# A change to a kernel

A Trainium2 kernel in raw Bass. Each change is traced through the code before it is run; then its result is given, and at the end why.

## The inputs

The reference program's inputs, by name, type and shape:

~~~text
L0_attn_x: float32 [4, 2048, 512]
L0_attn_ocr_context: float32 [4, 1024, 512]
L0_attn_Wq: float32 [512, 512]
L0_attn_bq: float32 [512]
L0_attn_Wk: float32 [512, 512]
L0_attn_bk: float32 [512]
L0_attn_Wv: float32 [512, 512]
L0_attn_bv: float32 [512]
L0_attn_Wo: float32 [512, 512]
L0_attn_bo: float32 [512]
L0_attn_ocr_bias: float32 [512]
L0_ffn_weight: float32 [512, 512]
L0_ffn_bias: float32 [512]
~~~

## The kernel

This version passes the check below. Parts that the changes do not touch are left out, as marked.

~~~python
import itertools
import math
from contextlib import ExitStack
import concourse.bass as bass
from concourse import mybir
F32 = mybir.dt.float32
F32R = mybir.dt.float32r
FP8 = mybir.dt.float8e4
ALU = mybir.AluOpType
ACT = mybir.ActivationFunctionType
AX = mybir.AxisListType
P = 128
D = 512
KB = D // P
B, S = 4, 2048
CH = 512
TT = CH // P
NCH = B * S // CH
QC = S // CH
HD = 32
HG = 4
NHG = D // (HG * HD)
NG = NHG * B
KT = S // P
SCALE = 1.0 / math.sqrt(HD)
BAND_R, BAND_V = 2, 0.1
EPS = 1e-5
FP6_MAX, QBLK, Q_EPS = 7.5, 32, 1e-30
NB = D // QBLK
GRID = 64.0
def at_least(eng, sem, value):
    if isinstance(value, int) and value <= 0:
        return
    eng.wait_ge(sem, value)
def f32(ap):
    return ap.bitcast(F32)
def build(nc, x, wq, wk, wv, wo, bq, bk, bv, bo, ocr_bias, ffn_w, ffn_b, out):
    x_ch = x.rearrange("(c t p) d -> c p t d", t=TT, p=P)
    out_ch = out.rearrange("(c t p) d -> c p t d", t=TT, p=P)
    def dram(name, shape):
        return nc.dram_tensor(name, shape, F32, kind="Internal").ap()
    q_hi_d, q_lo_d = dram("q_hi_d", (NHG * NCH, P, CH)), dram("q_lo_d", (NHG * NCH, P, CH))
    k_hi_d, k_lo_d = dram("k_hi_d", (NHG * NCH, P, CH)), dram("k_lo_d", (NHG * NCH, P, CH))
    v_d = dram("v_d", (NHG * NCH, TT, P, P))
    xb_d = dram("xb_d", (NCH, P, TT, D))
    wo_hi_d, wo_lo_d = dram("wo_hi_d", (P, KB, D)), dram("wo_lo_d", (P, KB, D))
    wd_hi_d, wd_lo_d = dram("wd_hi_d", (P, KB, D)), dram("wd_lo_d", (P, KB, D))
    o_hi_d, o_lo_d = dram("o_hi_d", (NHG * NCH, P, CH)), dram("o_lo_d", (NHG * NCH, P, CH))
    sum_d = dram("sum_d", (NHG * NCH, HG, CH))
    rec_d = dram("rec_d", (NHG * NCH, HG, CH))
    ctx = ExitStack()
    with ctx:
        def sem(name):
            return ctx.enter_context(nc.semaphore(name))
        ident = ctx.enter_context(nc.sbuf_tensor("ident", [P, P], F32))
        band_f = ctx.enter_context(nc.sbuf_tensor("band_f", [P, P + 2 * BAND_R], F32))
        project(nc, sem, ident, band_f, x_ch, wq, wk, wv, wo, bq, bk, bv, bo, ocr_bias, ffn_w,
                q_hi_d, q_lo_d, k_hi_d, k_lo_d, v_d, xb_d, wo_hi_d, wo_lo_d, wd_hi_d, wd_lo_d)
        attend(nc, sem, ident, band_f, q_hi_d, q_lo_d, k_hi_d, k_lo_d, v_d, o_hi_d, o_lo_d, sum_d, rec_d)
        finish(nc, sem, ident, ffn_b, xb_d, wo_hi_d, wo_lo_d, wd_hi_d, wd_lo_d, o_hi_d, o_lo_d, out_ch)
def blocks(ap):
    return ap.rearrange("p t (b k) -> p t b k", k=QBLK)
def ln_variance(nc, v, done, count, stats, mom):
    v.wait_ge(done, count)
    nc.vector.tensor_tensor(mom[:, 0, :], stats[:, :, 1], stats[:, :, 4], ALU.add).then_inc(done, 1)
    nc.vector.tensor_tensor(mom[:, 1, :], stats[:, :, 1], stats[:, :, 4], ALU.subtract).then_inc(done, 1)
    nc.vector.tensor_tensor(mom[:, 2, :], stats[:, :, 2], stats[:, :, 5], ALU.add).then_inc(done, 1)
    v.wait_ge(done, count + 3)
    nc.vector.tensor_scalar(mom[:, 0, :], mom[:, 0, :], 0.5, None, ALU.mult).then_inc(done, 1)
    nc.vector.tensor_tensor(mom[:, 1, :], mom[:, 1, :], mom[:, 1, :], ALU.mult).then_inc(done, 1)
    v.wait_ge(done, count + 5)
    nc.vector.scalar_tensor_tensor(out=mom[:, 3, :], in0=mom[:, 1, :], scalar=D / 4.0, in1=mom[:, 2, :],
                                   op0=ALU.mult, op1=ALU.add).then_inc(done, 1)
LN_STEPS = TT + 6
def project(nc, sem, ident, band_f, x_ch, wq, wk, wv, wo, bq, bk, bv, bo, ocr_bias, ffn_w,
# ... lines 76 to 88 left out
    NP = 3 * KB
    RING = 4
    ctx = ExitStack()
    with ctx:
        def sb(name, shape, dt=F32):
            return ctx.enter_context(nc.sbuf_tensor(name, shape, dt))
# ... lines 95 to 110 left out
        ps_t = ctx.enter_context(nc.psum_tensor("ps_t", [P, KB, CH], F32))
        ps_p = ctx.enter_context(nc.psum_tensor("ps_p", [P, RING, CH], F32))
        block = ctx.enter_context(nc.Block())
        @block.gpsimd
        def _(pool):
            nc.gpsimd.memset(ident[:], 0.0).then_inc(consts, 1)
            nc.gpsimd.memset(band_f[:], math.exp(BAND_V)).then_inc(consts, 1)
            nc.gpsimd.memset(eps[:], EPS).then_inc(consts, 1)
            pool.wait_ge(consts, 3)
            nc.gpsimd.affine_select(out=ident[:], in_=ident[:], compare_op=ALU.not_equal, fill=1.0, base=0,
                                    pattern=[[-1, P]], channel_multiplier=1).then_inc(consts, 1)
            nc.gpsimd.affine_select(out=band_f[:], in_=band_f[:], compare_op=ALU.is_ge, fill=1.0, base=0,
                                    pattern=[[1, P + 2 * BAND_R]], channel_multiplier=-1).then_inc(consts, 1)
            pool.wait_ge(consts, 5)
            nc.gpsimd.affine_select(out=band_f[:], in_=band_f[:], compare_op=ALU.is_ge, fill=1.0, base=2 * BAND_R,
                                    pattern=[[-1, P + 2 * BAND_R]], channel_multiplier=1).then_inc(consts, 1)
            def add_bias(c):
                pool.wait_ge(x_loaded, 16 * c + 16)
                at_least(pool, xb_out, 16 * c)
                nc.gpsimd.tensor_tensor(xb[:], xin[:], bo_row[:].unsqueeze(1).to_broadcast([P, TT, D]),
                                        ALU.add).then_inc(xb_ready, 1)
            pool.wait_ge(bo_loaded, 16)
            add_bias(0)
            add_bias(1)
            pool.wait_ge(wo_hi_done, 1)
            nc.gpsimd.tensor_tensor(wo_lo[:], wo_raw, f32(wo_hi[:]), ALU.subtract).then_inc(wo_split, 1)
            with pool.Fori(2, NCH) as c:
                add_bias(c)
# ... lines 139 to 201 left out
            def normalise(c):
                v.wait_ge(std_ready, c + 1)
                nc.vector.reciprocal(rstd[:], std[:]).then_inc(rstd_ready, 1)
                at_least(v, turned, KB * c)
                v.wait_ge(rstd_ready, c + 1)
                for t in range(TT):
                    nc.vector.tensor_scalar(xhat[:, t, :], xin[:, t, :], mom[:, 0, t:t + 1], rstd[:, t:t + 1],
                                            ALU.subtract, ALU.mult).then_inc(xhat_ready, 1)
# ... lines 210 to 270 left out
        def _(act):
            def std_of(c):
                act.wait_ge(ln_steps, LN_STEPS * c + LN_STEPS)
                nc.scalar.activation(std[:], mom[:, 3, :], ACT.Sqrt, bias=eps[:], scale=1.0 / D).then_inc(std_ready, 1)
            def split_w(n):
                act.wait_ge(w_loaded[n], 16)
                nc.scalar.activation(w_hi[:, n], w_raw[:, n], ACT.Copy).then_inc(w_hi_done, 1)
            def chunk(c, more, split_w=lambda n: None, first=False):
                split_w(0)
                for k in range(KB):
                    act.wait_ge(turned, KB * c + k + 1)
                    if k == 0:
                        at_least(act, proj_done, NP * c)
                    nc.scalar.activation(x_hi[:, k, :], ps_t[:, k, :], ACT.Copy).then_inc(xt_hi, 1)
                for n in range(2 * NHG):
                    if n in (1, 5):
                        split_w(n // 4 + 1)
                    if n == 3 and more:
                        std_of(c + 1)
                    act.wait_ge(proj_done, NP * c + n + 1)
                    at_least(act, part_out[n % RING], 64 * c + 32 * (n // RING))
                    nc.scalar.activation(s_hi[:, n % RING], ps_p[:, n % RING], ACT.Identity,
                                         bias=bias[:, n // NHG, n % NHG:n % NHG + 1]).then_inc(part_hi, 1)
                if first:
                    act.wait_ge(wo_loaded, 16)
                    nc.scalar.activation(wo_hi[:], wo_raw, ACT.Copy).then_inc(wo_hi_done, 1)
                    for k in range(KB):
                        act.wait_ge(wd_turned, k + 1)
                        nc.scalar.activation(wd_hi[:, k, :], ps_t[:, k, :], ACT.Copy).then_inc(wd_hi_done, 1)
            act.wait_ge(consts, 6)
            std_of(0)
            act.wait_ge(bias_ready, 1)
            chunk(0, True, split_w, True)
            with act.Fori(1, NCH - 1) as c:
                chunk(c, True)
            chunk(NCH - 1, False)
        @block.tensor
        def _(pe):
            def turn(c):
                pe.wait_ge(xhat_ready, TT * c + TT)
                if not isinstance(c, int):
                    pe.wait_ge(wd_lo_done, KB)
                for k in range(KB):
                    for t in range(TT):
                        last = nc.tensor.transpose(ps_t[:, k, t * P:(t + 1) * P], xhat[:, t, k * P:(k + 1) * P], ident[:])
                    last.then_inc(turned, 1)
            def turn_weights():
                pe.wait_ge(fw_quant, 5)
                for k in range(KB):
                    for t in range(TT):
                        last = nc.tensor.transpose(ps_t[:, k, t * P:(t + 1) * P], fw_d[:, t, k * P:(k + 1) * P], ident[:])
                    last.then_inc(wd_turned, 1)
            def products(c, n):
                if n % 4 == 0:
                    pe.wait_ge(w_split, n // 4 + 1)
                pe.wait_ge(bank_free, NP * c + n + 1)
                for k in range(KB):
                    if n == 0:
                        pe.wait_ge(xt_lo, KB * c + k + 1)
                    if n < 2 * NHG:
                        w, cols = n // NHG, slice(n % NHG * P, n % NHG * P + P)
                        terms = ((w_hi[:, w, k, cols], x_hi[:, k, :]), (w_hi[:, w, k, cols], x_lo[:, k, :]),
                                 (w_lo[:, w, k, cols], x_hi[:, k, :]))
                    else:
                        toks = slice(n % TT * P, n % TT * P + P)
                        terms = ((x_hi[:, k, toks], w_hi[:, 2, k, :]), (x_hi[:, k, toks], w_lo[:, 2, k, :]),
                                 (x_lo[:, k, toks], w_hi[:, 2, k, :]))
                    for j, (lhs, rhs) in enumerate(terms):
                        last = nc.tensor.matmul(ps_p[:, n % RING], lhs, rhs, start=(k == 0 and j == 0),
                                                stop=(k == KB - 1 and j == 2))
                last.then_inc(proj_done, 1)
            pe.wait_ge(consts, 6)
            turn(0)
            for n in range(NP):
                if n == 10:
                    turn_weights()
                products(0, n)
            with pe.Fori(1, NCH) as c:
                turn(c)
                for n in range(NP):
                    products(c, n)
def attend(nc, sem, ident, band_f, q_hi_d, q_lo_d, k_hi_d, k_lo_d, v_d, o_hi_d, o_lo_d, sum_d, rec_d):
    NU = NG * QC
    ST = NU * KT
    NM = ST // 2
    LEAD = 4
    ROWS = 3 * HD
    RING_S, RING_M = 3, 3
    MAXES = HG * TT * QC
    TURN_AFTER = 8
    SLOTS = 8
    PAIRS = KT // 2
    QUADS = PAIRS // 2
    SUM_LAG = 9
    PAIR_RING = 4
    NDEN = HG * CH // P
    q_loaded = [sem(f"q_loaded{i}") for i in range(QC)]
    k_loaded = [sem(f"k_loaded{i}") for i in range(QC)]
    v_loaded = [sem(f"v_loaded{i}") for i in range(QC)]
# ... lines 370 to 372 left out
    merged = [sem(f"merged{i}") for i in range(2)]
    pv_done, sum_done, o_copied, sum_copied, o_out, sum_out = (
        sem("pv_done"), sem("sum_done"), sem("o_copied"), sem("sum_copied"), sem("o_out"), sem("sum_out"))
    den_loaded, den_inverted, rec_out, rec_loaded = (
        sem("den_loaded"), sem("den_inverted"), sem("rec_out"), sem("rec_loaded"))
    o_scaled, o_hi_done, o_split = sem("o_scaled"), sem("o_hi_done"), sem("o_split")
    def near(s):
        u, kt = s // KT % QC, s % KT
        first, last = kt * P - BAND_R - u * CH, kt * P + P + BAND_R - u * CH
        a, b = max(first, 0), min(last, CH)
        return (a, b, a - first) if a < b else None
# ... lines 384 to 386 left out
    def turn_seq(unit):
        return MAXES * (unit + 1) + unit + (TURN_AFTER if unit < NU - 1 else 0)
    def max_at(s, m):
        at = HG * (s + KT + LEAD) + m
        return at // MAXES, at % MAXES
    ctx = ExitStack()
    with ctx:
        def sb(name, shape, dt=F32):
            return ctx.enter_context(nc.sbuf_tensor(name, shape, dt))
# ... lines 396 to 398 left out
        p_sb = sb("p_sb", [P, SLOTS, HG, CH])
        pair = sb("pair", [P, PAIR_RING, HG, CH])
        ones = sb("ones", [P, HD])
        o_lo, o_hi = sb("o_lo", [P, CH], F32R), sb("o_hi", [P, CH], F32R)
        o_st, sum_st, rec_b = f32(o_lo[:]), f32(o_hi[:]), f32(o_hi[:])
        den, rec = sb("den", [P, NDEN]), sb("rec", [P, NDEN])
        part_max = sb("part_max", [P, 2, HG * TT, QC])
        neg_max = sb("neg_max", [P, HG * TT])
        shift = sb("shift", [HG * TT, P], F32R)
        ps_s = ctx.enter_context(nc.psum_tensor("ps_s", [P, RING_S, CH], F32))
        ps_m = ctx.enter_context(nc.psum_tensor("ps_m", [P, RING_M, CH], F32))
        ps_o = ctx.enter_context(nc.psum_tensor("ps_o", [P, CH], F32))
        ps_d = ctx.enter_context(nc.psum_tensor("ps_d", [P, CH], F32))
        block = ctx.enter_context(nc.Block())
        @block.sync
        def _(sp):
            def load_q(g, u):
                for r, part in enumerate((q_hi_d, q_hi_d, q_lo_d)):
                    sp.dma_start(f32(q_st[r * HD:(r + 1) * HD, u]),
                                 part[QC * g + u].rearrange("(h d) t -> d h t", d=HD)).then_inc(q_loaded[u], 16)
            def load_k(g, u):
                for r, part in enumerate((k_hi_d, k_lo_d, k_hi_d)):
                    sp.dma_start(f32(k_st[r * HD:(r + 1) * HD, g % 2, u]),
                                 part[QC * g + u].rearrange("(h d) t -> d h t", d=HD)).then_inc(k_loaded[u], 16)
            def load_v(g, u):
                sp.dma_start(v_sb[:, u * TT:(u + 1) * TT, :],
                             v_d[QC * g + u].rearrange("t p d -> p t d")).then_inc(v_loaded[u], 16)
            def put_shift(unit):
                sp.wait_ge(max_taken, turn_seq(unit) + 1)
                sp.dma_start(f32(q_st[ROWS:ROWS + 1, unit % QC]).rearrange("o h (t q) -> o (h t) q", q=P),
                             f32(shift[:])).then_inc(shift_loaded, 16)
            def spread(unit_d):
                return unit_d.rearrange("h t -> (h t)").rearrange("(p n) -> p n", n=NDEN)
            def store_o(unit):
                sp.wait_ge(o_split, unit + 1)
                sp.dma_start(o_hi_d[unit], f32(o_hi[:])).then_inc(o_out, 16)
                sp.dma_start(o_lo_d[unit], f32(o_lo[:])).then_inc(o_out, 16)
            def store_sum(unit):
                sp.wait_ge(sum_copied, unit + 1)
                sp.dma_start(sum_d[unit], sum_st[::HD, :]).then_inc(sum_out, 16)
            def load_den(unit):
                sp.wait_ge(sum_out, 16 * (unit + 1))
                sp.dma_start(den[:], spread(sum_d[unit])).then_inc(den_loaded, 16)
            def store_rec(unit):
                sp.wait_ge(den_inverted, unit + 1)
                sp.dma_start(spread(rec_d[unit]), rec[:]).then_inc(rec_out, 16)
            def load_rec(unit):
                sp.wait_ge(rec_out, 16 * (unit + 1))
                sp.dma_start(rec_b, rec_d[unit].unsqueeze(1).to_broadcast([HG, HD, CH])).then_inc(rec_loaded, 16)
            for u in range(QC):
                load_q(0, u)
                load_k(0, u)
# ... lines 451 to 453 left out
            for unit in range(NU + 1):
                g, u = unit // QC, unit % QC
                for kt in range(KT):
                    s = KT * unit + kt
                    if unit > 0:
                        if kt == 7:
                            store_sum(unit - 1)
                        if kt == 8:
                            load_den(unit - 1)
                        if kt == 10:
                            store_rec(unit - 1)
                        if kt == 11:
                            load_rec(unit - 1)
                    if unit == NU:
                        continue
                    if 0 < g and u == 0 and kt == 3:
                        sp.wait_ge(pv_done, KT * unit)
                        load_v(g, QC - 1)
                    if g + 1 < NG:
# ... lines 473 to 475 left out
                        if kt in (5, 8) and u < 2:
                            sp.wait_ge(scored, HG * KT * QC * g)
                            load_k(g + 1, 2 * u + (kt == 8))
                        if u == QC - 1 and kt in (7, 11, 15):
                            n = (kt - 7) // 4
                            sp.wait_ge(pv_done, KT * unit + TT * (n + 1))
                            load_v(g + 1, n)
                    if 0 < g and u == 0 and kt == 1:
                        sp.wait_ge(scored, HG * (s - 1))
                        load_q(g, QC - 1)
                    if kt == KT - 2 and unit + 1 < NU:
                        put_shift(unit + 1)
                    if kt == KT - 1 and unit > 0:
                        store_o(unit - 1)
            store_o(NU - 1)
            sp.wait_ge(o_out, 32 * NU)
            sp.wait_ge(sum_out, 16 * NU)
            sp.wait_ge(rec_out, 16 * NU)
        @block.tensor
        def _(pe):
            def maximum(unit, j):
# ... lines 497 to 506 left out
            def turn(unit):
                seq = turn_seq(unit)
                pe.wait_ge(max_taken, seq - RING_M + 1)
                pe.wait_ge(max_row, unit + 1)
                nc.tensor.transpose(ps_m[0:HG * TT, seq % RING_M, 0:P], neg_max[:], ident[:]).then_inc(max_scored, 1)
            def ahead(unit, j):
                if unit < NU:
                    maximum(unit, j)
                if j == TURN_AFTER - 1 and unit <= NU:
                    turn(unit - 1)
            def score(s, h):
# ... lines 518 to 521 left out
                nc.tensor.matmul(ps_s[:, (HG * s + h) % RING_S, :],
                                 k_st[0:ROWS + 1, unit // QC % 2, kt // TT, h, kt % TT * P:(kt % TT + 1) * P],
                                 q_st[0:ROWS + 1, unit % QC, h, :], start=True, stop=True).then_inc(scored, 1)
            def weigh(s):
                unit, kt = s // KT, s % KT
                if kt == 0:
                    at_least(pe, o_copied, unit)
                if unit % QC == 0 and kt % TT == 0:
                    pe.wait_ge(v_loaded[kt // TT], 16 * (unit // QC + 1))
                pe.wait_ge(p_ready, HG * (s + 1))
                if near(s):
# ... lines 533 to 561 left out
        def _(act):
            def copy_o(unit):
                act.wait_ge(pv_done, KT * (unit + 1))
                at_least(act, o_out, 32 * unit)
                nc.scalar.activation(o_st, ps_o[:], ACT.Copy).then_inc(o_copied, 1)
            def copy_sum(unit):
                act.wait_ge(sum_done, QUADS * (unit + 1))
                at_least(act, o_out, 32 * unit)
                nc.scalar.activation(sum_st, ps_d[:], ACT.Copy).then_inc(sum_copied, 1)
            def o_high(unit):
                act.wait_ge(o_scaled, unit + 1)
                nc.scalar.activation(o_hi[:], o_st, ACT.Copy).then_inc(o_hi_done, 1)
            for s in range(ST):
                unit, kt = s // KT, s % KT
                if kt == 2 and unit > 0:
                    copy_o(unit - 1)
                if kt == 7 and unit > 0:
                    copy_sum(unit - 1)
                if kt == 14 and unit > 0:
                    o_high(unit - 1)
                if s >= SLOTS:
                    act.wait_ge(pv_done, s - SLOTS + 1)
                    act.wait_ge(paired, (s - SLOTS) // 2 + 1)
                for h in range(HG):
                    act.wait_ge(scored, HG * s + h + 1)
                    nc.scalar.activation(p_sb[:, s % SLOTS, h, :], ps_s[:, (HG * s + h) % RING_S, :], ACT.Exp,
                                         scale=SCALE).then_inc(p_ready, 1)
            copy_o(NU - 1)
            copy_sum(NU - 1)
            o_high(NU - 1)
        @block.vector
        def _(v):
            def take(unit, j):
                seq = max_seq(unit, j)
                n, col = j // (HG * TT), j % (HG * TT)
                v.wait_ge(max_scored, seq + 1)
                nc.vector.tensor_reduce(part_max[:, unit % 2, col, n:n + 1], ps_m[:, seq % RING_M, :], AX.X,
                                        ALU.max).then_inc(max_taken, 1)
            def rows(unit):
                v.wait_ge(max_taken, max_seq(unit, MAXES - 1) + 1)
                nc.vector.tensor_reduce(neg_max[:], part_max[:, unit % 2], AX.X, ALU.max, negate=True).then_inc(max_row, 1)
            def turn(unit):
                v.wait_ge(max_scored, turn_seq(unit) + 1)
                at_least(v, shift_loaded, 16 * unit)
                nc.vector.tensor_copy(shift[:], ps_m[0:HG * TT, turn_seq(unit) % RING_M, 0:P]).then_inc(max_taken, 1)
            def ahead(unit, j):
                if unit < NU:
                    take(unit, j)
                if j == 0 and unit <= NU:
                    rows(unit - 1)
                if j == TURN_AFTER - 1 and unit <= NU:
                    turn(unit - 1)
            def spread_band(s):
                if not near(s):
                    return
                q0, q1, f0 = near(s)
                v.wait_ge(p_ready, HG * (s + 1))
                view = p_sb[:, s % SLOTS, :, q0:q1]
                factor = band_f[:, f0:f0 + q1 - q0].unsqueeze(1).to_broadcast([P, HG, q1 - q0])
                nc.vector.tensor_tensor(view, view, factor, ALU.mult).then_inc(banded, 1)
            def invert(unit):
                v.wait_ge(den_loaded, 16 * (unit + 1))
                at_least(v, rec_out, 16 * unit)
                nc.vector.reciprocal(rec[:], den[:]).then_inc(den_inverted, 1)
            nc.vector.memset(ones[:], 1.0).then_inc(ones_set, 1)
            for j in range(MAXES):
                take(0, j)
            for j in range(HG * LEAD):
                ahead(1, j)
            for m in range(NM):
                if m > 0:
                    spread_band(2 * m - 1)
                for s in (2 * m, 2 * m + 1):
                    for h in range(HG):
                        ahead(*max_at(s, h))
                spread_band(2 * m)
                if m % PAIRS == 4 and m > PAIRS:
                    invert(m // PAIRS - 1)
            spread_band(2 * NM - 1)
            invert(NU - 1)
        @block.gpsimd
        def _(pool):
            def scale_o(unit):
                pool.wait_ge(o_copied, unit + 1)
                pool.wait_ge(rec_loaded, 16 * (unit + 1))
                nc.gpsimd.tensor_tensor(o_st, o_st, rec_b, ALU.mult).then_inc(o_scaled, 1)
            def o_low(unit):
                pool.wait_ge(o_hi_done, unit + 1)
                nc.gpsimd.tensor_tensor(o_lo[:], o_st, f32(o_hi[:]), ALU.subtract).then_inc(o_split, 1)
            for i in range(2):
                nc.gpsimd.memset(f32(k_st[ROWS:ROWS + 1, i]), 1.0).then_inc(ones_set, 1)
            for m in range(NM):
                s = 2 * m
                pool.wait_ge(p_ready, HG * (s + 2))
                if near(s) or near(s + 1):
                    pool.wait_ge(banded, bands_to[s + 1])
                at_least(pool, sum_done, (m - PAIR_RING) // 2 + 1)
                nc.gpsimd.tensor_tensor(pair[:, m % PAIR_RING], p_sb[:, s % SLOTS], p_sb[:, (s + 1) % SLOTS],
                                        ALU.add).then_inc(paired, 1)
                if m % 2 == 1:
                    pool.wait_ge(paired, m + 1)
                    pool.dma_start(pair[:, (m - 1) % PAIR_RING], pair[:, m % PAIR_RING],
                                   accum_op=ALU.add).then_inc(merged[m // 2 % 2], 16)
                if m % PAIRS == 5 and m > PAIRS:
                    scale_o(m // PAIRS - 1)
                if m % PAIRS == 6 and m > PAIRS:
                    o_low(m // PAIRS - 1)
            scale_o(NU - 1)
            o_low(NU - 1)
def finish(nc, sem, ident, ffn_b, xb_d, wo_hi_d, wo_lo_d, wd_hi_d, wd_lo_d, o_hi_d, o_lo_d, out_ch):
    wo_in, wd_in, o_in, xb_in, fb_in = (
        [sem(f"wo_in{i}") for i in range(2)], sem("wd_in"), [sem(f"o_in{i}") for i in range(2)],
        [sem(f"xb_in{i}") for i in range(2)], sem("fb_in"))
    fb_split, fb_ready, consts2 = sem("fb_split"), sem("fb_ready"), sem("consts2")
    out_projected, x1_ready, ln2_steps, std2_ready, rstd2_ready = (
        sem("out_projected"), sem("x1_ready"), sem("ln2_steps"), sem("std2_ready"), sem("rstd2_ready"))
    y_ready, quant, xd_ready, turned2, t_hi_done, t_lo_done = (
# ... lines 679 to 681 left out
    QS = TT + 3
    ctx = ExitStack()
    with ctx:
        def sb(name, shape, dt=F32):
            return ctx.enter_context(nc.sbuf_tensor(name, shape, dt))
        wo_hi, wo_lo = sb("wo_hi2", [P, KB, D], F32R), sb("wo_lo2", [P, KB, D], F32R)
        wd_hi, wd_lo = sb("wd_hi2", [P, KB, D], F32R), sb("wd_lo2", [P, KB, D], F32R)
        o_hi, o_lo = sb("o_hi2", [P, 2, NHG, CH], F32R), sb("o_lo2", [P, 2, NHG, CH], F32R)
        xb, x1 = sb("xb2", [P, 2, TT, D]), sb("x1", [P, 2, TT, D])
        y, y_q, xd = sb("y", [P, TT, D]), sb("y_q", [P, TT, D], FP8), sb("xd", [P, TT, D])
        t_hi, t_lo = sb("t_hi", [P, KB, CH], F32R), sb("t_lo", [P, KB, CH], F32R)
        res = sb("res", [P, 2, TT, D])
# ... lines 694 to 699 left out
        ps_t = ctx.enter_context(nc.psum_tensor("ps_t2", [P, KB, CH], F32))
        ps_r = ctx.enter_context(nc.psum_tensor("ps_r", [P, TT, CH], F32))
        block = ctx.enter_context(nc.Block())
        @block.sync
        def _(sp):
            def o_by_chunk(part_d, c):
                return part_d.rearrange("(g c) p t -> c p g t", g=NHG)[c]
            def load_o(c):
                at_least(sp, out_projected, TT * (c - 1))
                sp.dma_start(f32(o_hi[:, c % 2]), o_by_chunk(o_hi_d, c)).then_inc(o_in[c % 2], 16)
                sp.dma_start(f32(o_lo[:, c % 2]), o_by_chunk(o_lo_d, c)).then_inc(o_in[c % 2], 16)
            def load_xb(c):
                at_least(sp, x1_ready, TT * (c - 1))
                sp.dma_start(xb[:, c % 2], xb_d[c]).then_inc(xb_in[c % 2], 16)
            def store(c):
                sp.wait_ge(res_ready, TT * c + TT)
                sp.dma_start(out_ch[c], res[:, c % 2]).then_inc(out_done[c % 2], 16)
            sp.dma_start(f32(wo_hi[:]), wo_hi_d).then_inc(wo_in[0], 16)
            load_o(0)
            sp.dma_start(f32(wo_lo[:]), wo_lo_d).then_inc(wo_in[1], 16)
            load_xb(0)
            sp.dma_start(fb_raw[:], ffn_b.unsqueeze(0)).then_inc(fb_in, 16)
            load_o(1)
            sp.dma_start(f32(wd_hi[:]), wd_hi_d).then_inc(wd_in, 16)
            sp.dma_start(f32(wd_lo[:]), wd_lo_d).then_inc(wd_in, 16)
            load_xb(1)
            sp.wait_ge(fb_split, 2)
            sp.dma_start(f32(fb[1:2, :]), f32(fb_low[:])).then_inc(fb_ready, 16)
            for c in range(2, NCH + 2):
                if c < NCH:
                    load_o(c)
                    load_xb(c)
                store(c - 2)
            for i in range(2):
                sp.wait_ge(out_done[i], 16 * (NCH // 2))
        @block.gpsimd
        def _(pool):
            nc.gpsimd.memset(eps2[:], EPS).then_inc(consts2, 1)
            nc.gpsimd.memset(f32(ones2[:]), 1.0).then_inc(consts2, 1)
        @block.scalar
        def _(act):
            def high(c):
                for k in range(KB):
                    act.wait_ge(turned2, KB * c + k + 1)
                    if k == 0:
                        at_least(act, ffn_done, TT * c)
                    nc.scalar.activation(t_hi[:, k, :], ps_t[:, k, :], ACT.Copy).then_inc(t_hi_done, 1)
            def normalise(c):
                act.wait_ge(ln2_steps, LN_STEPS * c + LN_STEPS)
                nc.scalar.activation(std[:], mom[:, 3, :], ACT.Sqrt, bias=eps2[:], scale=1.0 / D).then_inc(std2_ready, 1)
                act.wait_ge(rstd2_ready, 2 * c + 2)
                at_least(act, quant, QS * c)
                for t in range(TT):
                    nc.scalar.activation(y[:, t, :], x1[:, c % 2, t, :], ACT.Identity, bias=nmr[:, t:t + 1],
                                         scale=rstd[:, t:t + 1]).then_inc(y_ready, 1)
            act.wait_ge(consts2, 2)
            act.wait_ge(fb_in, 16)
            nc.scalar.activation(fb[0:1, :], fb_raw[:], ACT.Copy).then_inc(fb_split, 1)
            normalise(0)
            for c in range(NCH):
                high(c)
                if c + 1 < NCH:
                    normalise(c + 1)
        @block.vector
        def _(v):
            def quantise(c, between):
                b3 = [P, TT, NB, QBLK]
                for t in range(TT):
                    v.wait_ge(y_ready, TT * c + t + 1)
                    nc.vector.tensor_reduce(peak[:, t, :], y[:, t, :].rearrange("p (b k) -> p b k", k=QBLK), AX.X,
                                            ALU.max, apply_absolute_value=True).then_inc(quant, 1)
                between(0)
                v.wait_ge(quant, QS * c + TT)
                nc.vector.tensor_scalar(qs[:], peak[:], GRID / FP6_MAX, GRID * Q_EPS, ALU.mult, ALU.max).then_inc(quant, 1)
                v.wait_ge(quant, QS * c + TT + 1)
                nc.vector.reciprocal(qr[:], qs[:]).then_inc(quant, 1)
                v.wait_ge(quant, QS * c + TT + 2)
                nc.vector.tensor_tensor(blocks(y_q[:]), blocks(y[:]), qr[:].unsqueeze(3).to_broadcast(b3),
                                        ALU.mult, saturate=False).then_inc(quant, 1)
                between(1)
                v.wait_ge(quant, QS * c + TT + 3)
                at_least(v, turned2, KB * c)
                nc.vector.tensor_tensor(blocks(xd[:]), blocks(y_q[:]), qs[:].unsqueeze(3).to_broadcast(b3),
                                        ALU.mult).then_inc(xd_ready, 1)
                between(2)
            def low(c):
                for k in range(KB):
                    v.wait_ge(t_hi_done, KB * c + k + 1)
                    nc.vector.tensor_tensor(t_lo[:, k, :], ps_t[:, k, :], f32(t_hi[:, k, :]),
                                            ALU.subtract).then_inc(t_lo_done, 1)
            def residual(c, tiles):
                for t in tiles:
                    if t == 0:
                        v.wait_ge(xb_in[c % 2], 16 * (c // 2 + 1))
                    v.wait_ge(out_projected, TT * c + t + 1)
                    nc.vector.tensor_tensor(x1[:, c % 2, t, :], ps_r[:, t, :], xb[:, c % 2, t, :], ALU.add).then_inc(x1_ready, 1)
                    v.wait_ge(x1_ready, TT * c + t + 1)
                    nc.vector.bn_stats(stats[:, t, :], x1[:, c % 2, t, :]).then_inc(ln2_steps, 1)
            def norm_factors(c):
                ln_variance(nc, v, ln2_steps, LN_STEPS * c + TT, stats, mom)
                v.wait_ge(std2_ready, c + 1)
                nc.vector.reciprocal(rstd[:], std[:]).then_inc(rstd2_ready, 1)
                v.wait_ge(rstd2_ready, 2 * c + 1)
                nc.vector.scalar_tensor_tensor(out=nmr[:], in0=mom[:, 0, :], scalar=-1.0, in1=rstd[:],
                                               op0=ALU.mult, op1=ALU.mult).then_inc(rstd2_ready, 1)
            def last_sum(c, t):
                if t == 0:
                    at_least(v, out_done[c % 2], 16 * (c // 2))
                v.wait_ge(ffn_done, TT * c + t + 1)
                nc.vector.tensor_tensor(res[:, c % 2, t, :], ps_r[:, t, :], x1[:, c % 2, t, :], ALU.add).then_inc(res_ready, 1)
            v.wait_ge(fb_split, 1)
            nc.vector.tensor_tensor(fb_low[:], fb_raw[:], f32(fb[0:1, :]), ALU.subtract).then_inc(fb_split, 1)
            residual(0, range(TT))
            norm_factors(0)
# ... lines 814 to 826 left out
        def _(pe):
            def out_project(c, tiles):
                for t in tiles:
                    if t == 0:
                        pe.wait_ge(o_in[c % 2], 32 * (c // 2 + 1))
                    if c == 1:
                        pe.wait_ge(x1_ready, t + 1)
                    if c > 1:
                        pe.wait_ge(res_ready, TT * (c - 2) + t + 1)
                    for k in range(NHG):
                        toks = slice(t * P, (t + 1) * P)
                        terms = ((o_hi[:, c % 2, k, toks], wo_hi[:, k, :]), (o_lo[:, c % 2, k, toks], wo_hi[:, k, :]),
                                 (o_hi[:, c % 2, k, toks], wo_lo[:, k, :]))
                        for j, (lhs, rhs) in enumerate(terms):
                            if c == 0 and t == 0 and k == 0 and j != 1:
                                pe.wait_ge(wo_in[j // 2], 16)
                            last = nc.tensor.matmul(ps_r[:, t, :], lhs, rhs, start=(k == 0 and j == 0),
                                                    stop=(k == NHG - 1 and j == 2))
                    last.then_inc(out_projected, 1)
            def turn(c):
                pe.wait_ge(xd_ready, c + 1)
                at_least(pe, t_lo_done, KB * c)
                for k in range(KB):
                    for t in range(TT):
                        last = nc.tensor.transpose(ps_t[:, k, t * P:(t + 1) * P], xd[:, t, k * P:(k + 1) * P], ident[:])
                    last.then_inc(turned2, 1)
# ... lines 853 to 882 left out
def kernel(L0_attn_x, L0_attn_ocr_context, L0_attn_Wq, L0_attn_bq, L0_attn_Wk, L0_attn_bk, L0_attn_Wv,
# ... lines 884 to 898 left out
    aps = {n: nc.dram_tensor(f"in_{n}", a.shape, mybir.dt.from_np(a.dtype), kind="ExternalInput").ap()
           for n, a in layout.items()}
    out = nc.dram_tensor("out_y", (B * S, D), F32, kind="ExternalOutput").ap()
# ... lines 902 to 905 left out
~~~

## The check

Each version is built for the chip and then run in the instruction-level simulator with its race detector on. The run must end, and the outputs must be finite and agree with the reference within bounds. A version can fail by a data race, a semaphore race, a deadlock, NaN or inf, wrong values, a read of memory that it has not written, or a refusal by the build. The simulator fills memory that was never written with NaN and refuses most reads of bytes that still belong to an earlier tile.

## Change 1, to the kernel above

~~~diff
--- before.py
+++ after.py
@@ -27,7 +27,10 @@
 EPS = 1e-5
 FP6_MAX, QBLK, Q_EPS = 7.5, 32, 1e-30
 NB = D // QBLK
+NDEN = QC * HG * CH // P
 GRID = 64.0
+def keys_of(part_d, g):
+    return part_d[QC * g:QC * (g + 1)].rearrange("u h t -> (u h t)").rearrange("(p n) -> p n", p=P)
 def at_least(eng, sem, value):
     if isinstance(value, int) and value <= 0:
         return
@@ -45,7 +48,7 @@
     xb_d = dram("xb_d", (NCH, P, TT, D))
     wo_hi_d, wo_lo_d = dram("wo_hi_d", (P, KB, D)), dram("wo_lo_d", (P, KB, D))
     wd_hi_d, wd_lo_d = dram("wd_hi_d", (P, KB, D)), dram("wd_lo_d", (P, KB, D))
-    o_hi_d, o_lo_d = dram("o_hi_d", (NHG * NCH, P, CH)), dram("o_lo_d", (NHG * NCH, P, CH))
+    o_d = dram("o_d", (NHG * NCH, P, CH))
     sum_d = dram("sum_d", (NHG * NCH, HG, CH))
     rec_d = dram("rec_d", (NHG * NCH, HG, CH))
     ctx = ExitStack()
@@ -56,8 +59,8 @@
         band_f = ctx.enter_context(nc.sbuf_tensor("band_f", [P, P + 2 * BAND_R], F32))
         project(nc, sem, ident, band_f, x_ch, wq, wk, wv, wo, bq, bk, bv, bo, ocr_bias, ffn_w,
                 q_hi_d, q_lo_d, k_hi_d, k_lo_d, v_d, xb_d, wo_hi_d, wo_lo_d, wd_hi_d, wd_lo_d)
-        attend(nc, sem, ident, band_f, q_hi_d, q_lo_d, k_hi_d, k_lo_d, v_d, o_hi_d, o_lo_d, sum_d, rec_d)
-        finish(nc, sem, ident, ffn_b, xb_d, wo_hi_d, wo_lo_d, wd_hi_d, wd_lo_d, o_hi_d, o_lo_d, out_ch)
+        attend(nc, sem, ident, band_f, q_hi_d, q_lo_d, k_hi_d, k_lo_d, v_d, o_d, sum_d, rec_d)
+        finish(nc, sem, ident, ffn_b, xb_d, wo_hi_d, wo_lo_d, wd_hi_d, wd_lo_d, o_d, sum_d, rec_d, out_ch)
 def blocks(ap):
     return ap.rearrange("p t (b k) -> p t b k", k=QBLK)
 def ln_variance(nc, v, done, count, stats, mom):
@@ -349,7 +352,7 @@
                 turn(c)
                 for n in range(NP):
                     products(c, n)
-def attend(nc, sem, ident, band_f, q_hi_d, q_lo_d, k_hi_d, k_lo_d, v_d, o_hi_d, o_lo_d, sum_d, rec_d):
+def attend(nc, sem, ident, band_f, q_hi_d, q_lo_d, k_hi_d, k_lo_d, v_d, o_d, sum_d, rec_d):
     NU = NG * QC
     ST = NU * KT
     NM = ST // 2
@@ -363,7 +366,6 @@
     QUADS = PAIRS // 2
     SUM_LAG = 9
     PAIR_RING = 4
-    NDEN = HG * CH // P
     q_loaded = [sem(f"q_loaded{i}") for i in range(QC)]
     k_loaded = [sem(f"k_loaded{i}") for i in range(QC)]
     v_loaded = [sem(f"v_loaded{i}") for i in range(QC)]
@@ -373,9 +375,7 @@
     merged = [sem(f"merged{i}") for i in range(2)]
     pv_done, sum_done, o_copied, sum_copied, o_out, sum_out = (
         sem("pv_done"), sem("sum_done"), sem("o_copied"), sem("sum_copied"), sem("o_out"), sem("sum_out"))
-    den_loaded, den_inverted, rec_out, rec_loaded = (
-        sem("den_loaded"), sem("den_inverted"), sem("rec_out"), sem("rec_loaded"))
-    o_scaled, o_hi_done, o_split = sem("o_scaled"), sem("o_hi_done"), sem("o_split")
+    den_loaded, den_inverted, rec_out = sem("den_loaded"), sem("den_inverted"), sem("rec_out")
     def near(s):
         u, kt = s // KT % QC, s % KT
         first, last = kt * P - BAND_R - u * CH, kt * P + P + BAND_R - u * CH
@@ -399,8 +399,7 @@
         p_sb = sb("p_sb", [P, SLOTS, HG, CH])
         pair = sb("pair", [P, PAIR_RING, HG, CH])
         ones = sb("ones", [P, HD])
-        o_lo, o_hi = sb("o_lo", [P, CH], F32R), sb("o_hi", [P, CH], F32R)
-        o_st, sum_st, rec_b = f32(o_lo[:]), f32(o_hi[:]), f32(o_hi[:])
+        o_st, sum_st = sb("o_st", [P, CH]), sb("sum_st", [P, CH])
         den, rec = sb("den", [P, NDEN]), sb("rec", [P, NDEN])
         part_max = sb("part_max", [P, 2, HG * TT, QC])
         neg_max = sb("neg_max", [P, HG * TT])
@@ -427,24 +426,18 @@
                 sp.wait_ge(max_taken, turn_seq(unit) + 1)
                 sp.dma_start(f32(q_st[ROWS:ROWS + 1, unit % QC]).rearrange("o h (t q) -> o (h t) q", q=P),
                              f32(shift[:])).then_inc(shift_loaded, 16)
-            def spread(unit_d):
-                return unit_d.rearrange("h t -> (h t)").rearrange("(p n) -> p n", n=NDEN)
             def store_o(unit):
-                sp.wait_ge(o_split, unit + 1)
-                sp.dma_start(o_hi_d[unit], f32(o_hi[:])).then_inc(o_out, 16)
-                sp.dma_start(o_lo_d[unit], f32(o_lo[:])).then_inc(o_out, 16)
+                sp.wait_ge(o_copied, unit + 1)
+                sp.dma_start(o_d[unit], o_st[:]).then_inc(o_out, 16)
             def store_sum(unit):
                 sp.wait_ge(sum_copied, unit + 1)
                 sp.dma_start(sum_d[unit], sum_st[::HD, :]).then_inc(sum_out, 16)
-            def load_den(unit):
-                sp.wait_ge(sum_out, 16 * (unit + 1))
-                sp.dma_start(den[:], spread(sum_d[unit])).then_inc(den_loaded, 16)
-            def store_rec(unit):
-                sp.wait_ge(den_inverted, unit + 1)
-                sp.dma_start(spread(rec_d[unit]), rec[:]).then_inc(rec_out, 16)
-            def load_rec(unit):
-                sp.wait_ge(rec_out, 16 * (unit + 1))
-                sp.dma_start(rec_b, rec_d[unit].unsqueeze(1).to_broadcast([HG, HD, CH])).then_inc(rec_loaded, 16)
+            def load_den(g):
+                sp.wait_ge(sum_out, 16 * QC * (g + 1))
+                sp.dma_start(den[:], keys_of(sum_d, g)).then_inc(den_loaded, 16)
+            def store_rec(g):
+                sp.wait_ge(den_inverted, g + 1)
+                sp.dma_start(keys_of(rec_d, g), rec[:]).then_inc(rec_out, 16)
             for u in range(QC):
                 load_q(0, u)
                 load_k(0, u)
@@ -458,12 +451,13 @@
                     if unit > 0:
                         if kt == 7:
                             store_sum(unit - 1)
-                        if kt == 8:
-                            load_den(unit - 1)
-                        if kt == 10:
-                            store_rec(unit - 1)
-                        if kt == 11:
-                            load_rec(unit - 1)
+                        if kt == 4:
+                            store_o(unit - 1)
+                    if 0 < unit < NU and u == 0:
+                        if kt == 9:
+                            load_den(g - 1)
+                        if kt == KT - 1:
+                            store_rec(g - 1)
                     if unit == NU:
                         continue
                     if 0 < g and u == 0 and kt == 3:
@@ -485,12 +479,9 @@
                         load_q(g, QC - 1)
                     if kt == KT - 2 and unit + 1 < NU:
                         put_shift(unit + 1)
-                    if kt == KT - 1 and unit > 0:
-                        store_o(unit - 1)
-            store_o(NU - 1)
-            sp.wait_ge(o_out, 32 * NU)
+            sp.wait_ge(o_out, 16 * NU)
             sp.wait_ge(sum_out, 16 * NU)
-            sp.wait_ge(rec_out, 16 * NU)
+            sp.wait_ge(rec_out, 16 * (NG - 1))
         @block.tensor
         def _(pe):
             def maximum(unit, j):
@@ -562,23 +553,18 @@
         def _(act):
             def copy_o(unit):
                 act.wait_ge(pv_done, KT * (unit + 1))
-                at_least(act, o_out, 32 * unit)
-                nc.scalar.activation(o_st, ps_o[:], ACT.Copy).then_inc(o_copied, 1)
+                at_least(act, o_out, 16 * unit)
+                nc.scalar.activation(o_st[:], ps_o[:], ACT.Copy).then_inc(o_copied, 1)
             def copy_sum(unit):
                 act.wait_ge(sum_done, QUADS * (unit + 1))
-                at_least(act, o_out, 32 * unit)
-                nc.scalar.activation(sum_st, ps_d[:], ACT.Copy).then_inc(sum_copied, 1)
-            def o_high(unit):
-                act.wait_ge(o_scaled, unit + 1)
-                nc.scalar.activation(o_hi[:], o_st, ACT.Copy).then_inc(o_hi_done, 1)
+                at_least(act, sum_out, 16 * unit)
+                nc.scalar.activation(sum_st[:], ps_d[:], ACT.Copy).then_inc(sum_copied, 1)
             for s in range(ST):
                 unit, kt = s // KT, s % KT
                 if kt == 2 and unit > 0:
                     copy_o(unit - 1)
                 if kt == 7 and unit > 0:
                     copy_sum(unit - 1)
-                if kt == 14 and unit > 0:
-                    o_high(unit - 1)
                 if s >= SLOTS:
                     act.wait_ge(pv_done, s - SLOTS + 1)
                     act.wait_ge(paired, (s - SLOTS) // 2 + 1)
@@ -588,7 +574,6 @@
                                          scale=SCALE).then_inc(p_ready, 1)
             copy_o(NU - 1)
             copy_sum(NU - 1)
-            o_high(NU - 1)
         @block.vector
         def _(v):
             def take(unit, j):
@@ -619,9 +604,9 @@
                 view = p_sb[:, s % SLOTS, :, q0:q1]
                 factor = band_f[:, f0:f0 + q1 - q0].unsqueeze(1).to_broadcast([P, HG, q1 - q0])
                 nc.vector.tensor_tensor(view, view, factor, ALU.mult).then_inc(banded, 1)
-            def invert(unit):
-                v.wait_ge(den_loaded, 16 * (unit + 1))
-                at_least(v, rec_out, 16 * unit)
+            def invert(g):
+                v.wait_ge(den_loaded, 16 * (g + 1))
+                at_least(v, rec_out, 16 * g)
                 nc.vector.reciprocal(rec[:], den[:]).then_inc(den_inverted, 1)
             nc.vector.memset(ones[:], 1.0).then_inc(ones_set, 1)
             for j in range(MAXES):
@@ -635,19 +620,11 @@
                     for h in range(HG):
                         ahead(*max_at(s, h))
                 spread_band(2 * m)
-                if m % PAIRS == 4 and m > PAIRS:
-                    invert(m // PAIRS - 1)
+                if m % (QC * PAIRS) == 6 and m > PAIRS:
+                    invert(m // (QC * PAIRS) - 1)
             spread_band(2 * NM - 1)
-            invert(NU - 1)
         @block.gpsimd
         def _(pool):
-            def scale_o(unit):
-                pool.wait_ge(o_copied, unit + 1)
-                pool.wait_ge(rec_loaded, 16 * (unit + 1))
-                nc.gpsimd.tensor_tensor(o_st, o_st, rec_b, ALU.mult).then_inc(o_scaled, 1)
-            def o_low(unit):
-                pool.wait_ge(o_hi_done, unit + 1)
-                nc.gpsimd.tensor_tensor(o_lo[:], o_st, f32(o_hi[:]), ALU.subtract).then_inc(o_split, 1)
             for i in range(2):
                 nc.gpsimd.memset(f32(k_st[ROWS:ROWS + 1, i]), 1.0).then_inc(ones_set, 1)
             for m in range(NM):
@@ -662,16 +639,13 @@
                     pool.wait_ge(paired, m + 1)
                     pool.dma_start(pair[:, (m - 1) % PAIR_RING], pair[:, m % PAIR_RING],
                                    accum_op=ALU.add).then_inc(merged[m // 2 % 2], 16)
-                if m % PAIRS == 5 and m > PAIRS:
-                    scale_o(m // PAIRS - 1)
-                if m % PAIRS == 6 and m > PAIRS:
-                    o_low(m // PAIRS - 1)
-            scale_o(NU - 1)
-            o_low(NU - 1)
-def finish(nc, sem, ident, ffn_b, xb_d, wo_hi_d, wo_lo_d, wd_hi_d, wd_lo_d, o_hi_d, o_lo_d, out_ch):
+def finish(nc, sem, ident, ffn_b, xb_d, wo_hi_d, wo_lo_d, wd_hi_d, wd_lo_d, o_d, sum_d, rec_d, out_ch):
     wo_in, wd_in, o_in, xb_in, fb_in = (
         [sem(f"wo_in{i}") for i in range(2)], sem("wd_in"), [sem(f"o_in{i}") for i in range(2)],
         [sem(f"xb_in{i}") for i in range(2)], sem("fb_in"))
+    rec_in = [sem(f"rec_in{i}") for i in range(2)]
+    o_scaled, o_high, o_split = sem("o_scaled"), sem("o_high"), sem("o_split")
+    den_in, den_turned, rec_last = sem("den_in"), sem("den_turned"), sem("rec_last")
     fb_split, fb_ready, consts2 = sem("fb_split"), sem("fb_ready"), sem("consts2")
     out_projected, x1_ready, ln2_steps, std2_ready, rstd2_ready = (
         sem("out_projected"), sem("x1_ready"), sem("ln2_steps"), sem("std2_ready"), sem("rstd2_ready"))
@@ -687,6 +661,8 @@
         wo_hi, wo_lo = sb("wo_hi2", [P, KB, D], F32R), sb("wo_lo2", [P, KB, D], F32R)
         wd_hi, wd_lo = sb("wd_hi2", [P, KB, D], F32R), sb("wd_lo2", [P, KB, D], F32R)
         o_hi, o_lo = sb("o_hi2", [P, 2, NHG, CH], F32R), sb("o_lo2", [P, 2, NHG, CH], F32R)
+        o_raw, o_rec = sb("o_raw", [P, 2, NHG, CH]), sb("o_rec", [P, 2, NHG, CH])
+        den, rec = sb("den2", [P, NDEN]), sb("rec2", [P, NDEN])
         xb, x1 = sb("xb2", [P, 2, TT, D]), sb("x1", [P, 2, TT, D])
         y, y_q, xd = sb("y", [P, TT, D]), sb("y_q", [P, TT, D], FP8), sb("xd", [P, TT, D])
         t_hi, t_lo = sb("t_hi", [P, KB, CH], F32R), sb("t_lo", [P, KB, CH], F32R)
@@ -702,29 +678,35 @@
         block = ctx.enter_context(nc.Block())
         @block.sync
         def _(sp):
-            def o_by_chunk(part_d, c):
-                return part_d.rearrange("(g c) p t -> c p g t", g=NHG)[c]
+            o_by_chunk = o_d.rearrange("(g c) p t -> c p g t", g=NHG)
             def load_o(c):
-                at_least(sp, out_projected, TT * (c - 1))
-                sp.dma_start(f32(o_hi[:, c % 2]), o_by_chunk(o_hi_d, c)).then_inc(o_in[c % 2], 16)
-                sp.dma_start(f32(o_lo[:, c % 2]), o_by_chunk(o_lo_d, c)).then_inc(o_in[c % 2], 16)
+                at_least(sp, o_split, NHG * (c - 1))
+                sp.dma_start(o_raw[:, c % 2], o_by_chunk[c]).then_inc(o_in[c % 2], 16)
+                if c == NCH - QC:
+                    sp.wait_ge(rec_last, 16)
+                for g in range(NHG):
+                    sp.dma_start(o_rec[:, c % 2, g, :],
+                                 rec_d[g * NCH + c].unsqueeze(1).to_broadcast([HG, HD, CH])).then_inc(rec_in[c % 2], 16)
             def load_xb(c):
                 at_least(sp, x1_ready, TT * (c - 1))
                 sp.dma_start(xb[:, c % 2], xb_d[c]).then_inc(xb_in[c % 2], 16)
             def store(c):
                 sp.wait_ge(res_ready, TT * c + TT)
                 sp.dma_start(out_ch[c], res[:, c % 2]).then_inc(out_done[c % 2], 16)
+            load_o(0)
             sp.dma_start(f32(wo_hi[:]), wo_hi_d).then_inc(wo_in[0], 16)
-            load_o(0)
             sp.dma_start(f32(wo_lo[:]), wo_lo_d).then_inc(wo_in[1], 16)
             load_xb(0)
             sp.dma_start(fb_raw[:], ffn_b.unsqueeze(0)).then_inc(fb_in, 16)
+            sp.dma_start(den[:], keys_of(sum_d, NG - 1)).then_inc(den_in, 16)
             load_o(1)
             sp.dma_start(f32(wd_hi[:]), wd_hi_d).then_inc(wd_in, 16)
             sp.dma_start(f32(wd_lo[:]), wd_lo_d).then_inc(wd_in, 16)
             load_xb(1)
             sp.wait_ge(fb_split, 2)
             sp.dma_start(f32(fb[1:2, :]), f32(fb_low[:])).then_inc(fb_ready, 16)
+            sp.wait_ge(den_turned, 1)
+            sp.dma_start(keys_of(rec_d, NG - 1), rec[:]).then_inc(rec_last, 16)
             for c in range(2, NCH + 2):
                 if c < NCH:
                     load_o(c)
@@ -736,6 +718,17 @@
         def _(pool):
             nc.gpsimd.memset(eps2[:], EPS).then_inc(consts2, 1)
             nc.gpsimd.memset(f32(ones2[:]), 1.0).then_inc(consts2, 1)
+            for c in range(1, NCH):
+                b = c % 2
+                pool.wait_ge(o_in[b], 16 * (c // 2 + 1))
+                pool.wait_ge(rec_in[b], 16 * NHG * (c // 2 + 1))
+                for g in range(NHG):
+                    nc.gpsimd.tensor_tensor(o_raw[:, b, g, :], o_raw[:, b, g, :], o_rec[:, b, g, :],
+                                            ALU.mult).then_inc(o_scaled, 1)
+                for g in range(NHG):
+                    pool.wait_ge(o_high, NHG * c + g + 1)
+                    nc.gpsimd.tensor_tensor(o_lo[:, b, g, :], o_raw[:, b, g, :], f32(o_hi[:, b, g, :]),
+                                            ALU.subtract).then_inc(o_split, 1)
         @block.scalar
         def _(act):
             def high(c):
@@ -752,14 +745,23 @@
                 for t in range(TT):
                     nc.scalar.activation(y[:, t, :], x1[:, c % 2, t, :], ACT.Identity, bias=nmr[:, t:t + 1],
                                          scale=rstd[:, t:t + 1]).then_inc(y_ready, 1)
+            def o_highs(c):
+                at_least(act, out_projected, TT * (c - 1))
+                for g in range(NHG):
+                    act.wait_ge(o_scaled, NHG * c + g + 1)
+                    nc.scalar.activation(o_hi[:, c % 2, g, :], o_raw[:, c % 2, g, :], ACT.Copy).then_inc(o_high, 1)
+            o_highs(0)
             act.wait_ge(consts2, 2)
             act.wait_ge(fb_in, 16)
             nc.scalar.activation(fb[0:1, :], fb_raw[:], ACT.Copy).then_inc(fb_split, 1)
+            o_highs(1)
             normalise(0)
             for c in range(NCH):
                 high(c)
                 if c + 1 < NCH:
                     normalise(c + 1)
+                if c + 2 < NCH:
+                    o_highs(c + 2)
         @block.vector
         def _(v):
             def quantise(c, between):
@@ -807,6 +809,17 @@
                     at_least(v, out_done[c % 2], 16 * (c // 2))
                 v.wait_ge(ffn_done, TT * c + t + 1)
                 nc.vector.tensor_tensor(res[:, c % 2, t, :], ps_r[:, t, :], x1[:, c % 2, t, :], ALU.add).then_inc(res_ready, 1)
+            v.wait_ge(o_in[0], 16)
+            v.wait_ge(rec_in[0], 16 * NHG)
+            for g in range(NHG):
+                nc.vector.tensor_tensor(o_raw[:, 0, g, :], o_raw[:, 0, g, :], o_rec[:, 0, g, :],
+                                        ALU.mult).then_inc(o_scaled, 1)
+            for g in range(NHG):
+                v.wait_ge(o_high, g + 1)
+                nc.vector.tensor_tensor(o_lo[:, 0, g, :], o_raw[:, 0, g, :], f32(o_hi[:, 0, g, :]),
+                                        ALU.subtract).then_inc(o_split, 1)
+            v.wait_ge(den_in, 16)
+            nc.vector.reciprocal(rec[:], den[:]).then_inc(den_turned, 1)
             v.wait_ge(fb_split, 1)
             nc.vector.tensor_tensor(fb_low[:], fb_raw[:], f32(fb[0:1, :]), ALU.subtract).then_inc(fb_split, 1)
             residual(0, range(TT))
@@ -827,13 +840,13 @@
         def _(pe):
             def out_project(c, tiles):
                 for t in tiles:
-                    if t == 0:
-                        pe.wait_ge(o_in[c % 2], 32 * (c // 2 + 1))
                     if c == 1:
                         pe.wait_ge(x1_ready, t + 1)
                     if c > 1:
                         pe.wait_ge(res_ready, TT * (c - 2) + t + 1)
                     for k in range(NHG):
+                        if t == 0:
+                            pe.wait_ge(o_split, NHG * c + k + 1)
                         toks = slice(t * P, (t + 1) * P)
                         terms = ((o_hi[:, c % 2, k, toks], wo_hi[:, k, :]), (o_lo[:, c % 2, k, toks], wo_hi[:, k, :]),
                                  (o_hi[:, c % 2, k, toks], wo_lo[:, k, :]))
~~~

### Trace

1. Hunks in order.
   - Globals: `NDEN = QC*HG*CH//P` = 4\*4\*512/128 = 64. `keys_of` views four (4,512) rows of `sum_d`/`rec_d` as [128,64].
   - `build`: `o_d` replaces `o_hi_d`/`o_lo_d`; `sum_d` and `rec_d` also go to `finish`.
   - `attend` names: `rec_loaded`, `o_scaled`, `o_hi_done`, `o_split` go; `o_st` and `sum_st` become separate F32 tensors; `den`, `rec` grow to 64 columns.
   - `attend` sync: `store_o` at kt 4, `load_den(g-1)` at kt 9, `store_rec(g-1)` at kt 15, once per group; final waits change.
   - `attend` scalar: `o_high` gone; `copy_sum` waits on `sum_out`.
   - `attend` vector: `invert(g)` at m % 32 == 6.
   - `attend` gpsimd: `scale_o` and `o_low` gone.
   - `finish`: new `o_raw`, `o_rec`, `den2`, `rec2`; semaphores `rec_in`, `o_scaled`, `o_high`, `o_split`, `den_in`, `den_turned`, `rec_last`. Scaling and splitting move here: chunk 0 on vector, chunks 1 to 15 on gpsimd, rounding on scalar; PE waits on `o_split`.

2. Space in `attend`. The three left-out allocation lines are bounded by uses: `q_st` 4\*4\*512\*4 = 32768 bytes, `k_st` 65536, `v_sb` 8192. Printed: `p_sb` 65536, `pair` 32768, `o_st` and `sum_st` 4096. That is 208896. Small tensors: `ones` 128, `den`+`rec` 512, `part_max` 512, `neg_max` 64, `shift` 512, `ident` 512, `band_f` 528, together 2768. The total is 211664 against 208 KiB = 212992, the approximate usable size the Trainium skill's SBUF page gives. It fits by about 1,200 bytes, though the three shapes are inferred.

3. Space in `finish`. Weights 32 KiB, `o_hi`/`o_lo` 32, `o_raw`/`o_rec` 32, `xb`/`x1` 32, `y`, `y_q`, `xd` 18, `t_hi`/`t_lo` 16, `res` 16, `den2`/`rec2` 0.5: 178.5 KiB plus small tensors. This is far from the limit.

4. `o_st` and `sum_st` in `attend`. Is a staging tensor overwritten during its store? `copy_o(unit)` waits `o_out` at 16\*unit, and `store_o(unit)` waits `o_copied` at unit+1. Unit 0 waits nothing, unit 1 waits 16, unit 63 waits 1008. The next store on that semaphore follows the copy, so no two are in flight together. `copy_sum` with `sum_out` has the same form. At unit 64 the sync loop still reaches kt 4 and kt 7 before `continue`, so 64 stores of each exist and both final waits of 1024 are met.

5. Group denominators. `load_den(0)` runs at unit 4, kt 9, waiting `sum_out` 64, which covers all four stores issued. `invert` fires at m = 38, 70, ..., 486, with g = 0, 1, ..., 14. `store_rec(g)` waits `den_inverted` g+1, and precedes `load_den(g+1)` on sync, so `den` is free. `invert(g)` waits `rec_out` 16\*g, so `rec` is free. Fifteen stores give 240 = 16\*(NG-1).

6. Can vector at m = 38 block sync before `load_den(0)`? Score tile 76, 77 is unit 4, kt 12 and 13. The load needs `store_sum(3)` at kt 7, hence `copy_sum(3)` before score tile 71. Vector's turn for unit 5 comes in the same m before `invert`, so `put_shift(5)` at kt 14 is not behind it. `store_rec` at kt 15 comes after that. No cycle appears in the printed lines; parts of `score`, `weigh` and `maximum` are left out.

7. Indexing and the last group in `finish`. Unit = g\*16 + c, so `o_d` and `rec_d[g * NCH + c]` agree. Group 15 covers units 60 to 63, which are head group 3, chunks 12 to 15. Its reciprocal is written by `keys_of(rec_d, NG - 1)`, and `load_o(12)` waits `rec_last` 16 before reading. Closed by `if c == NCH - QC:`.

8. Operands. The new gpsimd and vector operations touch SBUF only, so the Trainium skill's PSUM rule that GpSimd cannot reach PSUM is kept. `o_raw` and `o_rec` are written by DMA under `o_in` and `rec_in` before use. Each `rec_in[b]` receives four DMAs per chunk and the wait asks for all 64, then 128 after reuse.

9. Who increments `o_scaled`? Two engines do. Vector, for chunk 0, after `v.wait_ge(o_in[0], 16)` and `v.wait_ge(rec_in[0], 16 * NHG)`, issues four multiplies with `.then_inc(o_scaled, 1)`. Gpsimd, from c = 1, waits only `o_in[1]` at 16 and `rec_in[1]` at 64, then issues four multiplies with `.then_inc(o_scaled, 1)`.

10. Is gpsimd's first increment ordered after vector's fourth? Its waits are on slot 1's DMAs. `load_o(1)` has `at_least(sp, o_split, 0)`, which emits nothing, and sync waits for no compute before it. Sync issues `load_o(0)` first, but the Trainium skill's DMA page states that completion is not FIFO per issuing engine. Even if slot 0 lands first, nothing makes vector finish before gpsimd starts. The first gpsimd wait on later work is `o_high` at 5, after all four multiplies.

11. What does the reader assume? Scalar runs `o_highs(0)`: `act.wait_ge(o_scaled, NHG * c + g + 1)`, values 1, 2, 3, 4. It takes 1 to mean that vector scaled `o_raw[:, 0, 0]`. One gpsimd increment for chunk 1 also meets it, with vector having done none. The wait at 4 can be met by four gpsimd increments alone. Scalar would then read chunk 0 while vector multiplies it in place. For chunk 1, `o_highs(1)` waits 5 to 8, and 5 may equally be four gpsimd plus one vector or the reverse. Only 8 is unambiguous. The count identifies no producer.

12. `o_split` has the same shape. Vector increments it for chunk 0, gpsimd for chunk 1. Gpsimd's first subtract waits `o_high` 5, which follows scalar's rounding of chunk 0 but not vector's subtracts after it. PE's `pe.wait_ge(o_split, NHG * c + k + 1)` at 1 to 4 can therefore be met by a mixture. `o_high` itself has scalar as its only producer.

13. Later chunks, briefly. From c = 2 gpsimd alone feeds both counts. `o_highs(c)` waits `out_projected` at 4(c-1), so chunk c-2 has left the `o_hi`/`o_lo` slot. `load_o(c)` waits `o_split` 4(c-1), so `o_raw` is free. At c = 15 these are 56 and 56. Scalar runs `o_highs(c + 2)` after `normalise(c + 1)`, which already needed projection c+1; no deadlock.

14. Weighing. The `attend` half holds, and `finish` holds from chunk 2 on. The first fault is `o_scaled`: waits 1 to 4 on scalar can be met by unordered increments from vector or gpsimd. It exists in the ordering whatever the actual timing. `o_split` repeats it later. A data race on `o_raw[:, 0]` is the consequence, but the ambiguous wait is met first. The forecast is a semaphore race.

Verdict before the run: it fails with a semaphore race (chance of passing: 9 in 100).

### Result

The version failed with a semaphore race.

~~~text
SemaphoreRace: Pool (I-48292) increments semaphore 178:o_scaled from 4 to 5 and is not ordered after Activation (I-48503)'s wait for it >= 1, which can be met by DVE (I-48921) (incremented it to 1) and also by this update: on hardware the wait may pass after either.
~~~

## Trying a fix

Steps 9 to 11 found this: Pool's 4-to-5 increment of `o_scaled` is chunk 1's, unordered against DVE's four and Activation's wait for 1. Step 12 gives the same slip on `o_split`. Making Pool wait for `o_split` at `NHG` before chunk 1 orders both handovers.

~~~diff
--- before.py
+++ after.py
@@ -719,4 +719,5 @@
             nc.gpsimd.memset(eps2[:], EPS).then_inc(consts2, 1)
             nc.gpsimd.memset(f32(ones2[:]), 1.0).then_inc(consts2, 1)
+            pool.wait_ge(o_split, NHG)
             for c in range(1, NCH):
                 b = c % 2
~~~

Before Pool's first increment, only vector feeds `o_split`, so 4 means vector's subtracts ended, after scalar's `o_scaled` waits 1 to 4. Pool's `o_split` increments also follow the four that PE's and sync's waits count. Chunk 0's scaling and splitting need nothing from Pool's loop, so no cycle appears. No tensor or semaphore is added. What remains is a fault the first one hid, perhaps involving left-out lines of `finish`. Chance of passing: 88 in 100.

The patched version passed the check.

The run confirms that the patched version passes, though not on a chip. The patch cures both handovers with one wait, and its forecast held: no further fault showed. It gives up an overlap: Pool's chunk 1 multiplies now wait for vector's chunk 0 subtracts as well as its multiplies. Separate semaphores for chunk 0 would also identify the producer.

## Why change 1 failed

The deciding rule is a settled point about counted waits. An increment that a wait did not count is safe when it is ordered after that wait, or after the increments that the wait counted. Pool's chunk 1 multiplies had neither order. Before the change, both names were semaphores of `attend` that gpsimd alone incremented, so no second engine's increment could meet a wait on them.

A chip could be harmed: engines run in parallel and synchronise only through semaphores, and DMA completion is not FIFO per issuing engine. Scalar could round an unscaled `o_raw[:, 0, 0, :]` (not run).

The trace in hindsight. The forecast before the first run was right, by the reported cause: steps 9 to 11 name it. Recounted, these hold: waits 1 to 4 and 5 to 8, NDEN 64, `load_o(2)` waiting `o_split` 4, 15 stores giving 240. Step 12's `o_split` fault was not reported on its own. In the patched version Pool's added wait for 4 precedes its increments of both counts, while PE's and sync's waits stay unchanged, and that version passes. Step 2 inferred three shapes from uses, and step 6 left parts of `score`, `weigh` and `maximum` open; the pass shows that the allocation fits and that no deadlock arises there.

To carry over. When a change lets two engines increment one counted semaphore, check for each wait that every increment it does not count is ordered after that wait, or after the increments that it counts. A wait for the second engine's own DMA loads gives neither order when the engine that issued them waited for no compute before.
